# A change to a kernel

A Trainium2 kernel in Tile for eight cores. Each change is traced through the code before it is run; then its result is given, and at the end why.

## The inputs

From the reference program:

~~~python
kernel_name = 'mk_macaron_d1_jaxref_r8_aba1bb'
~~~

The reference program's inputs, by name, type and shape, before any split over the cores:

~~~text
L0_attn_x: bfloat16 [16, 256, 128]
L0_attn_w_q: bfloat16 [16, 128, 64]
L0_attn_w_k: bfloat16 [16, 128, 64]
L0_attn_w_v: bfloat16 [16, 128, 64]
L0_attn_w_o: bfloat16 [1024, 128]
L0_ffn_gate_weight: bfloat16 [8, 128]
L0_ffn_ln_gamma: bfloat16 [128]
L0_ffn_ln_beta: bfloat16 [128]
L0_ffn_wi: bfloat16 [8, 128, 512]
L0_ffn_wo: bfloat16 [8, 512, 128]
L0_ffn_conf_w1: bfloat16 [64, 128]
L0_ffn_conf_b1: bfloat16 [64]
L0_ffn_conf_w2: bfloat16 [1, 64]
L0_ffn_conf_b2: bfloat16 [1]
L0_ffn_comp_w: bfloat16 [1, 128]
L0_ffn_comp_b: bfloat16 [1]
~~~

## The kernel

This version passes the check below.

~~~python
import concourse.bass as bass
import concourse.tile as tile
from concourse import mybir
from concourse.masks import make_identity
F32 = mybir.dt.float32
BF = mybir.dt.bfloat16
F16 = mybir.dt.float16
ALU = mybir.AluOpType
ACTF = mybir.ActivationFunctionType
AX = mybir.AxisListType
EPS = 1e-5
NE = 8
CAP = 256
NSLOT = 1024
LIM = 128
RLO, RHI = 1e-30, 1e30
I32 = mybir.dt.int32
ALL = [list(range(8))]
def input_shard_spec():
    return {"L0_attn_x": (("core_a", "core_b", "hbm"), None, None)}
def kernel(tc, ins, outs):
    nc = tc.nc
    ins = {k: v[tuple(slice(None) for _ in v.shape)] for k, v in ins.items()}
    outs = [o[tuple(slice(None) for _ in o.shape)] for o in outs]
    V, S, T, G = nc.vector, nc.scalar, nc.tensor, nc.gpsimd
    with (
        tc.sbuf_pool(name="cst", bufs=1) as cst,
        tc.sbuf_pool(name="wk", bufs=1) as wk,
        tc.sbuf_pool(name="rot", bufs=2) as rot,
        tc.psum_pool(name="pa", bufs=2) as pa,
        tc.psum_pool(name="pb", bufs=4) as pb,
        tc.manual_schedule(engines={mybir.EngineType.PE, mybir.EngineType.Activation, mybir.EngineType.DVE}),
    ):
        def psA(dtype=F32, w=1024):
            return pa.tile([128, w], dtype, name="psA", tag="psA")
        def psB(dtype=F32, w=512):
            return pb.tile([128, w], dtype, name="psB", tag="psB")
        X = wk.tile([128, 4, 128], BF, name="X")
        gw = cst.tile([10, 128], BF, name="gw")
        nc.sync.dma_start(out=X[:].rearrange("p (b r) h -> p b r h", b=2),
                          in_=ins["L0_attn_x"].rearrange("b (p r) h -> p b r h", r=2))
        nc.scalar.dma_start(out=gw[0:8, :], in_=ins["L0_ffn_gate_weight"])
        nc.scalar.dma_start(out=gw[8:9, :], in_=ins["L0_ffn_ln_gamma"].rearrange("(o h) -> o h", o=1))
        nc.sync.dma_start(out=gw[9:10, :], in_=ins["L0_ffn_ln_beta"].rearrange("(o h) -> o h", o=1))
        WI = cst.tile([128, NE, 512], BF, name="WI")
        WO = cst.tile([128, NE, 4, 128], BF, name="WO")
        nc.sync.dma_start(out=WI[:], in_=ins["L0_ffn_wi"].rearrange("e h i -> h e i"))
        nc.sync.dma_start(out=WO[:], in_=ins["L0_ffn_wo"].rearrange("e (p c) h -> p e c h", c=4))
        WQ = cst.tile([128, 16, 64], BF, name="WQ")
        WK = cst.tile([128, 16, 64], BF, name="WK")
        WV = cst.tile([128, 16, 64], BF, name="WV")
        WP = cst.tile([128, 8, 128], BF, name="WP")
        nc.sync.dma_start(out=WQ[:], in_=ins["L0_attn_w_q"].rearrange("h d k -> d h k"))
        nc.sync.dma_start(out=WK[:], in_=ins["L0_attn_w_k"].rearrange("h d k -> d h k"))
        nc.sync.dma_start(out=WV[:], in_=ins["L0_attn_w_v"].rearrange("h d k -> d h k"))
        nc.sync.dma_start(out=WP[:], in_=ins["L0_attn_w_o"].rearrange("(c p) d -> p c d", p=128))
        WIv = WI[:].rearrange("h e (i c) -> h e i c", c=4)
        S.preload_act_table_set("natural_log_exp_and_others")
        ones = cst.tile([128, 512], BF, name="ones")
        V.memset(ones[:], 1.0)
        eps1 = cst.tile([128, 1], F32, name="eps1")
        V.memset(eps1[:], EPS)
        eps2 = cst.tile([128, 1], F32, name="eps2")
        V.memset(eps2[:], EPS * EPS)
        idb = cst.tile([128, 128], BF, name="idb")
        make_identity(nc, idb[:])
        tie = cst.tile([128, NE], F32, name="tie")
        G.iota(tie[:], pattern=[[1, NE]], base=0, channel_multiplier=0, allow_small_or_imprecise_dtypes=True)
        us = cst.tile([128, 128], BF, name="us")
        G.affine_select(out=us[:], in_=ones[:, 0:128], pattern=[[1, 128]], compare_op=ALU.is_gt, fill=0.0,
                        base=0, channel_multiplier=-1)
        ui = cst.tile([128, 128], BF, name="ui")
        G.affine_select(out=ui[:], in_=ones[:, 0:128], pattern=[[1, 128]], compare_op=ALU.is_ge, fill=0.0,
                        base=0, channel_multiplier=-1)
        class Moe:
            pass
        def warm(n, w=512):
            p = psB()
            for _ in range(n):
                T.matmul(p[:, 0:w], ones[:, 0:128], ones[:, 0:w], start=True, stop=True)
        def m_new(x, nm):
            M = Moe()
            M.x, M.nm = x, nm
            for f in ("st", "mv", "r", "nb", "xn", "xnT", "mx", "oh", "d", "rk", "slot", "base", "gk", "pl", "pr", "wt"):
                setattr(M, f, {})
            return M
        def tl(M, f, b, shape, dt=F32):
            if b in getattr(M, f):
                return getattr(M, f)[b]
            t = wk.tile(shape, dt, name=f"{M.nm}{f}{b}")
            getattr(M, f)[b] = t
            return t
        def m_stat(M, b, i):
            if i == 0:
                tl(M, "st", b, [128, 2, 6])
                tl(M, "mv", b, [128, 2, 2])
            V.bn_stats(out=M.st[b][:, i, :], in_=M.x[b][:, i, :])
            if i == 1:
                for k in range(2):
                    V.bn_aggr(out=M.mv[b][:, k, :], in_=M.st[b][:, k, :])
        def m_rs(M, b, two=True):
            w = 4 if two else 2
            a = wk.tile([128, w], F32, name=f"{M.nm}a{b}")
            if two:
                S.activation(a[:, 2:4], M.mv[b][:, :, 1], ACTF.Ln, scale=1.0 + EPS, bias=eps2[:])
            S.activation(a[:, 0:2], M.mv[b][:, :, 1], ACTF.Ln, bias=eps1[:])
            r = tl(M, "r", b, [128, w])
            S.activation(r[:], a[:], ACTF.Exp, scale=-0.5)
        def m_xn(M, b, engines):
            r, mv = M.r[b], M.mv[b]
            w = 2 if r.shape[1] == 4 else 0
            xn = tl(M, "xn", b, [128, 2, 128], BF)
            if "S" in engines:
                nb = tl(M, "nb", b, [128, 2])
                V.scalar_tensor_tensor(out=nb[:], in0=mv[:, :, 0], scalar=-1.0, in1=r[:, w:w + 2], op0=ALU.mult,
                                       op1=ALU.mult)
            for i in range(2):
                if engines[i] == "S":
                    S.activation(xn[:, i, :], M.x[b][:, i, :], ACTF.Identity, scale=r[:, w + i:w + i + 1],
                                 bias=nb[:, i:i + 1])
                else:
                    (V if engines[i] == "V" else G).tensor_scalar(
                        out=xn[:, i, :], in0=M.x[b][:, i, :], scalar1=mv[:, i, 0:1], scalar2=r[:, w + i:w + i + 1],
                        op0=ALU.subtract, op1=ALU.mult)
        def m_tr(M, b):
            pt = psB(BF, 1024)
            for i in range(2):
                T.transpose(pt[:, i * 128:(i + 1) * 128], M.xn[b][:, i, :], idb[:])
            xnT = tl(M, "xnT", b, [128, 256], BF)
            V.tensor_copy(xnT[:], pt[:, 0:256])
        def mm(o, l, rr, st=False, last=False):
            T.matmul(o, l, rr, start=st, stop=last, skip_group_check=True)
        def m_logit(M, b):
            pl = M.pl[b] = psB()
            for i, g in enumerate((bh, bl)):
                mm(pl[:, 0:16], ones[:, 0:128], g[:].rearrange("p j e -> p (j e)"), st=i == 0)
            for i in range(2):
                for g in (gh, gl):
                    mm(pl[:, 8 * i:8 * i + 8], M.xnT[b][:, i * 128:(i + 1) * 128], g[:], last=g is gl)
        def b8(t2):
            return t2.unsqueeze(2).to_broadcast([128, 2, 8])
        def be(t8):
            return t8.unsqueeze(1).to_broadcast([128, 2, 8])
        def m_top(M, b):
            L = M.pl[b][:, 0:16].rearrange("p (j e) -> p j e", j=2)
            mx = tl(M, "mx", b, [128, 2])
            V.tensor_reduce(out=mx[:], in_=L, axis=AX.X, op=ALU.max)
            oh = tl(M, "oh", b, [128, 2, 8], BF)
            V.tensor_tensor(out=oh[:], in0=L, in1=b8(mx[:]), op=ALU.is_ge)
            d = tl(M, "d", b, [128, 2, 8])
            V.tensor_tensor(out=d[:], in0=L, in1=b8(mx[:]), op=ALU.subtract)
        def m_rank(M, b):
            pr = M.pr[b] = psB()
            oh = M.oh[b]
            f = oh[:].rearrange("p j e -> p (j e)")
            mm(pr[:, 0:16], us[:], f, st=True)
            mm(pr[:, 0:8], us[:], oh[:, 1, :])
            mm(pr[:, 8:16], ui[:], oh[:, 0, :], last=b == 0)
            if b == 1:
                for q in range(2):
                    mm(pr[:, 0:16].rearrange("p (j e) -> p j e", j=2), ones[:, 0:128], be(M.oh[0][:, q, :]))
                for q in range(4):
                    mm(pr[:, 16:24], ones[:, 0:128], M.oh[q // 2][:, q % 2, :], last=q == 3)
        def m_slot(M, b):
            prv = M.pr[b][:, 0:16].rearrange("p (j e) -> p j e", j=2)
            ok = wk.tile([128, 2, 8], F32, name=f"{M.nm}ok{b}")
            V.scalar_tensor_tensor(out=ok[:], in0=prv, scalar=float(LIM), in1=M.oh[b][:], op0=ALU.is_lt, op1=ALU.mult)
            sl = wk.tile([128, 2, 8], F32, name=f"{M.nm}sl{b}")
            V.tensor_tensor(out=sl[:], in0=prv, in1=be(ebase[:]), op=ALU.add)
            V.tensor_tensor(out=sl[:], in0=sl[:], in1=ok[:], op=ALU.mult)
            slot = tl(M, "slot", b, [128, 2])
            V.tensor_reduce(out=slot[:], in_=sl[:], axis=AX.X, op=ALU.add)
            rk = tl(M, "rk", b, [128, 2, 8])
            V.tensor_copy(rk[:], prv)
        def m_base(M, b):
            hr = wk.tile([128, 2, 2], F32, name=f"{M.nm}hr{b}")
            G.tensor_scalar(out=hr[:, 0, :], in0=M.r[b][:, 0:2], scalar1=0.5, scalar2=1.0, op0=ALU.mult, op1=ALU.add)
            G.tensor_tensor(out=hr[:, 1, :], in0=M.mv[b][:, :, 0], in1=M.r[b][:, 0:2], op=ALU.mult)
            G.tensor_scalar(out=hr[:, 1, :], in0=hr[:, 1, :], scalar1=-0.5, scalar2=None, op0=ALU.mult)
            base = tl(M, "base", b, [128, 2, 128])
            for i in range(2):
                G.tensor_scalar(out=base[:, i, :], in0=M.x[b][:, i, :], scalar1=hr[:, 0, i:i + 1],
                                scalar2=hr[:, 1, i:i + 1], op0=ALU.mult, op1=ALU.add)
        def m_dsel(M, hf, j):
            V.tensor_scalar(out=M.D[:, hf, j, :], in0=iota[:, hf * 512:(hf + 1) * 512],
                            scalar1=M.slot[j // 2][:, j % 2:j % 2 + 1], scalar2=None, op0=ALU.is_equal)
        def second(M):
            r2 = wk.tile([128, 4, 8], F32, name="o_r2", tag="o_r2")
            for b in range(2):
                rb = r2[:, 2 * b:2 * b + 2, :]
                V.tensor_scalar(out=rb, in0=M.rk[b][:], scalar1=float(LIM - 1), scalar2=0.0, op0=ALU.subtract,
                                op1=ALU.max)
                V.tensor_tensor(out=rb, in0=rb, in1=M.oh[b][:], op=ALU.mult)
            with tc.For_i(0, NE, 1) as e:
                s2 = wk.tile([128, 4], F32, name="o_s2", tag="o_s2")
                V.tensor_copy(s2[:], r2[:, :, bass.ds(e, 1)].rearrange("p j o -> p (j o)"))
                D2 = wk.tile([128, 4, 128], BF, name="o_D2", tag="o_D2")
                p2 = psB()
                c2 = psB(BF, 1024)
                for j in range(4):
                    V.tensor_scalar(out=D2[:, j, :], in0=iota[:, 0:128], scalar1=s2[:, j:j + 1], scalar2=None,
                                    op0=ALU.is_equal)
                    T.matmul(p2[:, 0:128], M.xn[j // 2][:, j % 2, :], D2[:, j, :], start=j == 0, stop=j == 3)
                for j in range(4):
                    T.transpose(c2[:, j * 128:(j + 1) * 128], D2[:, j, :], idb[:])
                C2 = wk.tile([128, 512], BF, name="o_C2", tag="o_C2")
                V.tensor_copy(C2[:], c2[:, 0:512])
                X2 = wk.tile([128, 128], BF, name="o_X2", tag="o_X2")
                V.tensor_scalar(out=X2[:], in0=p2[:, 0:128], scalar1=gam, scalar2=bet, op0=ALU.mult, op1=ALU.add)
                wi2 = wk.tile([128, 512], BF, name="o_wi", tag="o_wi")
                V.tensor_copy(wi2[:], WI[:, bass.ds(e, 1), :].rearrange("h o i -> h (o i)"))
                wo2 = wk.tile([128, 4, 128], BF, name="o_wo", tag="o_wo")
                V.tensor_copy(wo2[:], WO[:, bass.ds(e, 1), :, :].rearrange("p o c h -> p (o c) h"))
                wi2v = wi2[:].rearrange("h (i c) -> h i c", c=4)
                h2 = psA()
                for c in range(4):
                    T.matmul(h2[:, c * 128:(c + 1) * 128], wi2v[:, :, c], X2[:], start=True, stop=True)
                H2 = wk.tile([128, 4, 128], BF, name="o_H2", tag="o_H2")
                S.activation(H2[:].rearrange("p c t -> p (c t)"), h2[:, 0:512], ACTF.Gelu)
                o2 = psB()
                for c in range(4):
                    T.matmul(o2[:, 0:128], H2[:, c, :], wo2[:, c, :], start=c == 0, stop=c == 3)
                e2 = wk.tile([128, 128], BF, name="o_e2", tag="o_e2")
                V.tensor_copy(e2[:], o2[:, 0:128])
                q2 = psA()
                for j in range(4):
                    T.matmul(q2[:, j * 128:(j + 1) * 128], C2[:, j * 128:(j + 1) * 128], e2[:], start=True, stop=True)
                for j in range(4):
                    V.scalar_tensor_tensor(out=M.base[j // 2][:, j % 2, :], in0=q2[:, j * 128:(j + 1) * 128],
                                           scalar=M.gk[j // 2][:, j % 2:j % 2 + 1], in1=M.base[j // 2][:, j % 2, :], op0=ALU.mult, op1=ALU.add)
        def m_alloc(M):
            M.D = wk.tile([128, 2, 4, 512], BF, name="D", tag="D")
            M.XT = wk.tile([128, NSLOT], BF, name="XT", tag="XT")
            M.C = wk.tile([128, NE, 512], BF, name="C", tag="C")
        def m_main(M, emit, done, pre=None, last=False):
            nm = M.nm
            D, XT, C = M.D, M.XT, M.C
            cnt = wk.tile([128, 8], F32, name=nm + "cnt")
            S.copy(cnt[:], M.pr[1][:, 16:24])
            every = wk.tile([128, 8, 8], F32, name=nm + "every")
            with tc.collective(replica_groups=ALL, shared_outs=[every[:]], sems=1) as cc:
                (rs,) = cc.sems
                cc.remote_dma_broadcast_einops(every[:], cnt[:], remote_sem=rs, repeat="R p e -> S p R e")
                cc.wait_inc(rs, 16, acquire=[every[:]])
            for b in range(2):
                S.activation(M.d[b][:], M.d[b][:], ACTF.Exp)
            S.preload_act_table(ACTF.Gelu)
            s16 = wk.tile([128, 4], F16, name=nm + "s16")
            for b in range(2):
                S.copy(s16[:, 2 * b:2 * b + 2], M.slot[b][:])
            pds = [psB(), psB()]
            def disp(hf, j):
                T.matmul(pds[hf][:], M.xn[j // 2][:, j % 2, :], D[:, hf, j, :], start=j == 0, stop=j == 3)
            phs, eos, pos = {}, {}, {}
            def ffn1(k):
                ph = phs[k] = psA()
                for a in range(2):
                    e = 2 * k + a
                    for c in range(4):
                        o = a * 512 + c * 128
                        T.matmul(ph[:, o:o + 128], WIv[:, e, :, c], XT[:, e * 128:(e + 1) * 128],
                                 start=True, stop=True)
            Hs = {}
            def gelu(k):
                H = Hs[k] = rot.tile([128, 2, 4, 128], BF, name="H")
                S.activation(H[:].rearrange("p a c t -> p (a c t)"), phs[k][:], ACTF.Gelu)
            def ffn2(k):
                po = pos[k] = psB()
                for a in range(2):
                    for c in range(4):
                        T.matmul(po[:, a * 128:(a + 1) * 128], Hs[k][:, a, c, :], WO[:, 2 * k + a, c, :],
                                 start=c == 0, stop=c == 3)
            def evac(k):
                eo = eos[k] = rot.tile([128, 256], BF, name="eo")
                V.tensor_copy(eo[:], pos[k][:, 0:256])
            def onehots(k):
                for e in (2 * k, 2 * k + 1):
                    V.tensor_scalar(out=C[:, e, :], in0=bc[:], scalar1=pidx[:, e:e + 1], scalar2=None, op0=ALU.is_equal)
            for j in range(4):
                if (0, j) not in done:
                    m_dsel(M, 0, j)
            for j in range(4):
                disp(0, j)
            S.activation(XT[:, 0:512], pds[0][:], ACTF.Identity, scale=gam, bias=bet)
            for j in range(4):
                if (1, j) not in done:
                    m_dsel(M, 1, j)
            for j in range(4):
                disp(1, j)
            V.tensor_scalar(out=XT[:, 512:1024], in0=pds[1][:], scalar1=gam, scalar2=bet, op0=ALU.mult, op1=ALU.add)
            pbc = psB(F16, 1024)
            for j in range(4):
                T.transpose(pbc[:, j * 128:(j + 1) * 128], s16[:, j:j + 1].to_broadcast([128, 128]), id16[:])
            bc = wk.tile([128, 512], F16, name=nm + "bc")
            V.tensor_copy(bc[:], pbc[:, 0:512])
            if pre:
                pre()
            ffn1(0)
            gelu(0)
            ffn1(1)
            gelu(1)
            onehots(0)
            m_base(M, 0)
            m_base(M, 1)
            ffn2(0)
            ffn1(2)
            gelu(2)
            evac(0)
            onehots(1)
            pc = psB()
            def comb(k):
                for a in range(2):
                    for j in range(4):
                        T.matmul(pc[:, j * 128:(j + 1) * 128], C[:, 2 * k + a, j * 128:(j + 1) * 128],
                                 eos[k][:, a * 128:(a + 1) * 128], start=(k == 0 and a == 0 and j == 0),
                                 stop=(k == 3 and a == 1), skip_group_check=True)
            ffn2(1)
            ffn1(3)
            gelu(3)
            comb(0)
            evac(1)
            onehots(2)
            sm = wk.tile([128, 4], F32, name=nm + "sm")
            off = wk.tile([128, 8], F32, name=nm + "off")
            em = wk.tile([128, 8, 8], F32, name=nm + "em")
            V.tensor_tensor(out=em[:], in0=every[:].rearrange("p r e -> p e r"),
                            in1=mask[:].unsqueeze(1).to_broadcast([128, 8, 8]), op=ALU.mult)
            for b in range(2):
                V.tensor_reduce(out=sm[:, 2 * b:2 * b + 2], in_=M.d[b][:], axis=AX.X, op=ALU.add)
            V.tensor_reduce(out=off[:], in_=em[:], axis=AX.X, op=ALU.add)
            wt = wk.tile([128, 4], F32, name=nm + "wt")
            V.reciprocal(wt[:], sm[:])
            ffn2(2)
            comb(1)
            evac(2)
            grs = {}
            for b in range(2):
                gr = grs[b] = wk.tile([128, 2, 8], F32, name=f"{nm}gr{b}")
                V.tensor_tensor(out=gr[:], in0=M.rk[b][:], in1=be(off[:]), op=ALU.add)
            cm = wk.tile([128, 1], F32, name=nm + "cm")
            V.tensor_reduce(out=cm[:], in_=cnt[:], axis=AX.X, op=ALU.max)
            for b in range(2):
                V.scalar_tensor_tensor(out=grs[b][:], in0=grs[b][:], scalar=float(CAP), in1=M.oh[b][:],
                                       op0=ALU.is_lt, op1=ALU.mult)
            onehots(3)
            for b in range(2):
                gk = tl(M, "gk", b, [128, 2])
                V.tensor_reduce(out=gk[:], in_=grs[b][:], axis=AX.X, op=ALU.add)
            flag = wk.tile([128, 1], I32, name=nm + "flag")
            V.tensor_scalar(out=flag[:], in0=cm[:], scalar1=float(LIM), scalar2=None, op0=ALU.is_gt)
            for b in range(2):
                V.scalar_tensor_tensor(out=M.gk[b][:], in0=M.gk[b][:], scalar=0.5, in1=wt[:, 2 * b:2 * b + 2],
                                       op0=ALU.mult, op1=ALU.mult)
            ffn2(3)
            comb(2)
            evac(3)
            comb(3)
            more = nc.values_load(flag[0:1, 0:1], min_val=0, max_val=1)
            with tc.If(more > 0):
                second(M)
            if not last:
                S.preload_act_table_set("natural_log_exp_and_others")
            for j in range(4):
                emit(j, pc[:, j * 128:(j + 1) * 128], M.gk[j // 2][:, j % 2:j % 2 + 1], M.base[j // 2][:, j % 2, :])
        M1 = m_new([X[:, 0:2, :], X[:, 2:4, :]], "m1")
        for j in range(4):
            m_stat(M1, j // 2, j % 2)
        pgw = psB(BF, 1024)
        T.transpose(pgw[:, 0:10], gw[:], idb[0:10, 0:10])
        gate10 = cst.tile([128, 10], F32, name="gate10")
        S.copy(gate10[:], pgw[:, 0:10])
        gate, gam, bet = gate10[:, 0:8], gate10[:, 8:9], gate10[:, 9:10]
        gg = cst.tile([128, 8], F32, name="gg")
        G.tensor_scalar(out=gg[:], in0=gate, scalar1=gam, scalar2=None, op0=ALU.mult)
        gh = cst.tile([128, 8], BF, name="gh")
        gl = cst.tile([128, 8], BF, name="gl")
        G.tensor_copy(gh[:], gg[:])
        G.tensor_tensor(out=gl[:], in0=gg[:], in1=gh[:], op=ALU.subtract)
        bg = cst.tile([128, 8], F32, name="bg")
        G.tensor_scalar(out=bg[:], in0=gate, scalar1=bet, scalar2=None, op0=ALU.mult)
        G.tensor_scalar(out=tie[:], in0=tie[:], scalar1=-(2.0 ** -24), scalar2=None, op0=ALU.mult)
        G.tensor_tensor(out=bg[:], in0=bg[:], in1=tie[:], op=ALU.add)
        bh = cst.tile([128, 2, 8], BF, name="bh")
        bl = cst.tile([128, 2, 8], BF, name="bl")
        bgb = bg[:].unsqueeze(1).to_broadcast([128, 2, 8])
        G.tensor_copy(bh[:], bgb)
        G.tensor_tensor(out=bl[:], in0=bgb, in1=bh[:], op=ALU.subtract)
        m_rs(M1, 0)
        m_rs(M1, 1)
        ebase = cst.tile([128, NE], F32, name="ebase")
        G.iota(ebase[:], pattern=[[128, NE]], base=1, channel_multiplier=0, allow_small_or_imprecise_dtypes=True)
        iota = cst.tile([128, NSLOT], F16, name="iota")
        G.iota(iota[:], pattern=[[1, NSLOT]], base=1, channel_multiplier=0, allow_small_or_imprecise_dtypes=True)
        id16 = cst.tile([128, 128], F16, name="id16")
        G.tensor_copy(id16[:], idb[:])
        pidx = cst.tile([128, NE], F32, name="pidx")
        G.iota(pidx[:], pattern=[[128, NE]], base=1, channel_multiplier=1, allow_small_or_imprecise_dtypes=True)
        mtab = cst.tile([128, 8, 8], F32, name="mtab")
        G.memset(mtab[:], 1.0)
        G.affine_select(out=mtab[:], in_=mtab[:], pattern=[[1, 8], [-1, 8]], compare_op=ALU.is_gt, fill=0.0,
                        base=0, channel_multiplier=0)
        vaug = wk.tile([128, 4, 16, 65], BF, name="vaug")
        G.memset(vaug[:, :, :, 64:65], 1.0)
        m_xn(M1, 0, "VS")
        m_xn(M1, 1, "VS")
        warm(6)
        m_tr(M1, 0)
        m_tr(M1, 1)
        warm(1)
        m_logit(M1, 0)
        m_logit(M1, 1)
        m_top(M1, 0)
        m_top(M1, 1)
        warm(1)
        m_rank(M1, 0)
        m_rank(M1, 1)
        warm(3)
        m_slot(M1, 0)
        m_slot(M1, 1)
        m_alloc(M1)
        pid = V.partition_id()
        mask = cst.tile([128, 8], F32, name="mask")
        x1 = [wk.tile([128, 2, 128], F32, name=f"x1{b}") for b in range(2)]
        A = m_new(x1, "at")
        def emit1(j, pcj, wkj, basej):
            b, i = divmod(j, 2)
            V.scalar_tensor_tensor(out=x1[b][:, i, :], in0=pcj, scalar=wkj, in1=basej, op0=ALU.mult, op1=ALU.add)
            m_stat(A, b, i)
            if i == 1:
                m_rs(A, b, two=False)
        m_main(M1, emit1, (), pre=lambda: V.tensor_copy(
            mask[:], mtab[:, bass.ds(pid, 1), :].rearrange("p a r -> p (a r)")))
        base2 = {}
        x2 = [wk.tile([128, 2, 128], F32, name=f"x2{b}") for b in range(2)]
        QK = wk.tile([128, 16, 512], BF, name="QK")
        wqf = WQ[:].rearrange("d h k -> d (h k)")
        wkf = WK[:].rearrange("d h k -> d (h k)")
        wvf = WV[:].rearrange("d h k -> d (h k)")
        def a_base(b):
            hr = wk.tile([128, 2, 2], F32, name=f"athr{b}")
            G.tensor_scalar(out=hr[:, 0, :], in0=A.r[b][:, 0:2], scalar1=1.0, scalar2=None, op0=ALU.add)
            G.tensor_tensor(out=hr[:, 1, :], in0=A.mv[b][:, :, 0], in1=A.r[b][:, 0:2], op=ALU.mult)
            G.tensor_scalar(out=hr[:, 1, :], in0=hr[:, 1, :], scalar1=-1.0, scalar2=None, op0=ALU.mult)
            bs = base2[b] = wk.tile([128, 2, 128], F32, name=f"base2{b}")
            for i in range(2):
                G.tensor_scalar(out=bs[:, i, :], in0=x1[b][:, i, :], scalar1=hr[:, 0, i:i + 1],
                                scalar2=hr[:, 1, i:i + 1], op0=ALU.mult, op1=ALU.add)
        def vproj(j, hf):
            p = psB()
            T.matmul(p[:], A.xnT[j // 2][:, (j % 2) * 128:(j % 2 + 1) * 128], wvf[:, hf * 512:(hf + 1) * 512],
                     start=True, stop=True)
            S.copy(vaug[:, j, hf * 8:(hf + 1) * 8, 0:64], p[:].rearrange("p (h k) -> p h k", h=8))
        def qkproj(u):
            b, hp = divmod(u, 8)
            p = psB()
            for i, w in enumerate((wqf, wkf)):
                T.matmul(p[:, i * 256:(i + 1) * 256], w[:, hp * 128:(hp + 1) * 128], A.xnT[b][:], start=True, stop=True)
            V.tensor_copy(QK[:, u, :], p[:])
        PTs, zns, zts, paccs = {}, {}, {}, {}
        rcs = wk.tile([128, 16, 4], F32, name="rcs")
        def score(u):
            ps = psA()
            for mi in range(2):
                for a in range(2):
                    T.matmul(ps[:, a * 512 + mi * 256:a * 512 + mi * 256 + 256],
                             QK[64 * a:64 * a + 64, u, 256 + mi * 128:256 + mi * 128 + 128],
                             QK[64 * a:64 * a + 64, u, 0:256], start=True, stop=True)
            PT = PTs[u] = rot.tile([128, 2, 2, 256], BF, name="PT", bufs=3)
            S.activation(PT[:].rearrange("p a m q -> p (a m q)"), ps[:], ACTF.Exp, scale=0.125)
        def pv(u):
            b, hp = divmod(u, 8)
            PT = PTs[u]
            pz = psB()
            for qt in range(2):
                for a in range(2):
                    o = (qt * 2 + a) * 65
                    for mi in range(2):
                        T.matmul(pz[:, o:o + 65], PT[:, a, mi, qt * 128:(qt + 1) * 128],
                                 vaug[:, 2 * b + mi, 2 * hp + a, :], start=mi == 0, stop=mi == 1)
            pzv = pz[:, 0:260].rearrange("p (g k) -> p g k", g=4)
            rc = rcs[:, u, :]
            V.reciprocal(rc, pzv[:, :, 64])
            if hp % 2 == 0:
                zns[u // 2] = rot.tile([128, 2, 256], BF, name="zn", bufs=3)
            V.tensor_tensor(out=zns[u // 2][:, :, (hp % 2) * 128:(hp % 2 + 1) * 128].rearrange(
                                "p q (a k) -> p q a k", a=2),
                            in0=pzv[:, :, 0:64].rearrange("p (q a) k -> p q a k", q=2),
                            in1=rc.rearrange("p (q a) -> p q a", q=2).unsqueeze(3).to_broadcast([128, 2, 2, 64]),
                            op=ALU.mult)
        def ztr(g):
            pzt = psB(BF, 1024)
            for qt in range(2):
                for c in range(2):
                    T.transpose(pzt[:, (qt * 2 + c) * 128:(qt * 2 + c + 1) * 128],
                                zns[g][:, qt, c * 128:(c + 1) * 128], idb[:])
            zT = zts[g] = rot.tile([128, 512], BF, name="zT", bufs=2)
            V.tensor_copy(zT[:], pzt[:, 0:512])
        def zproj(g):
            b, k = divmod(g, 4)
            if k == 0:
                paccs[b] = psB()
            po = paccs[b]
            for qt in range(2):
                for c in range(2):
                    mm(po[:, qt * 128:(qt + 1) * 128], zts[g][:, (qt * 2 + c) * 128:(qt * 2 + c + 1) * 128],
                       WP[:, 2 * k + c, :], st=k == 0 and c == 0 and qt == 0, last=k == 3 and c == 1)
        M3 = m_new(x2, "m3")
        def zout(b):
            for i in range(2):
                V.tensor_tensor(out=x2[b][:, i, :], in0=paccs[b][:, i * 128:(i + 1) * 128], in1=base2[b][:, i, :],
                                op=ALU.add)
        def attn_max():
            QKF = QK[:].rearrange("p u t -> p (u t)")
            VF = vaug[:].rearrange("p j h k -> p j (h k)")
            Z2 = wk.tile([128, 4, 1024], BF, name="g_Z")
            with tc.For_i(0, 8, 1) as hp:
                qk = wk.tile([128, 2, 512], BF, name="g_q", tag="g_q")
                vd = wk.tile([128, 4, 130], BF, name="g_v", tag="g_v")
                for b in range(2):
                    V.tensor_copy(qk[:, b, :], QKF[:, bass.ds(hp * 512 + b * 4096, 512)])
                V.tensor_copy(vd[:], VF[:, :, bass.ds(hp * 130, 130)])
                for b in range(2):
                    for a in range(2):
                        for qt in range(2):
                            p = slice(64 * a, 64 * a + 64)
                            ps = psB()
                            T.matmul(ps[:, 0:256], qk[p, b, qt * 128:qt * 128 + 128],
                                     qk[p, b, 256:512], start=True, stop=True)
                            nm = wk.tile([128, 1], F32, name="g_nm", tag="g_nm")
                            V.tensor_reduce(out=nm[:], in_=ps[:, 0:256], axis=AX.X, op=ALU.max)
                            V.tensor_scalar(out=nm[:], in0=nm[:], scalar1=-0.125, scalar2=None, op0=ALU.mult)
                            P = wk.tile([128, 256], BF, name="g_P", tag="g_P")
                            S.activation(P[:], ps[:, 0:256], ACTF.Exp, scale=0.125, bias=nm[:])
                            pt = psB(BF, 1024)
                            for mi in range(2):
                                T.transpose(pt[:, mi * 128:(mi + 1) * 128], P[:, mi * 128:(mi + 1) * 128], idb[:])
                            PT = wk.tile([128, 256], BF, name="g_PT", tag="g_PT")
                            V.tensor_copy(PT[:], pt[:, 0:256])
                            pz = psB()
                            for mi in range(2):
                                T.matmul(pz[:, 0:65], PT[:, mi * 128:(mi + 1) * 128],
                                         vd[:, 2 * b + mi, a * 65:a * 65 + 65],
                                         start=mi == 0, stop=mi == 1)
                            rc = wk.tile([128, 1], F32, name="g_rc", tag="g_rc")
                            V.reciprocal(rc[:], pz[:, 64:65])
                            V.tensor_scalar(out=Z2[:, 2 * b + qt, bass.ds(hp * 128 + a * 64, 64)],
                                            in0=pz[:, 0:64], scalar1=rc[:], scalar2=None, op0=ALU.mult)
            for j in range(4):
                zt = wk.tile([128, 1024], BF, name="g_zt", tag="g_zt")
                pt = psB(BF, 1024)
                for c in range(8):
                    T.transpose(pt[:, c * 128:(c + 1) * 128], Z2[:, j, c * 128:(c + 1) * 128], idb[:])
                V.tensor_copy(zt[:], pt[:])
                po = psB()
                for c in range(8):
                    T.matmul(po[:, 0:128], zt[:, c * 128:(c + 1) * 128], WP[:, c, :], start=c == 0, stop=c == 7)
                V.tensor_tensor(out=x2[j // 2][:, j % 2, :], in0=po[:, 0:128], in1=base2[j // 2][:, j % 2, :], op=ALU.add)
        m_xn(A, 0, "VS")
        warm(2)
        m_tr(A, 0)
        qkproj(0)
        qkproj(1)
        m_xn(A, 1, "GG")
        vproj(0, 0)
        score(0)
        vproj(1, 0)
        a_base(0)
        a_base(1)
        todo = {
            0: [lambda: vproj(0, 1)],
            1: [lambda: vproj(1, 1)],
            2: [lambda: m_tr(A, 1)],
            4: [lambda: vproj(2, 0)],
            5: [lambda: vproj(3, 0)],
            7: [lambda: vproj(2, 1)],
            8: [lambda: vproj(3, 1)],
            10: [lambda: zout(0), lambda: m_stat(M3, 0, 0), lambda: m_stat(M3, 0, 1)],
            11: [lambda: m_rs(M3, 0), lambda: m_xn(M3, 0, "GG"), lambda: m_base(M3, 0)],
            12: [lambda: m_tr(M3, 0)],
            13: [lambda: m_logit(M3, 0), lambda: m_top(M3, 0)],
            14: [lambda: m_rank(M3, 0), lambda: m_alloc(M3), lambda: m_slot(M3, 0)],
            15: [lambda: m_dsel(M3, 0, 0), lambda: m_dsel(M3, 0, 1)],
        }
        for u in range(16):
            if u + 1 < 16:
                score(u + 1)
            if u > 0:
                pv(u - 1)
            if u + 2 < 16:
                qkproj(u + 2)
            if u >= 3 and u % 2 == 1:
                ztr((u - 3) // 2)
            if u >= 4 and u % 2 == 0:
                zproj((u - 4) // 2)
            for f in todo.get(u, ()):
                f()
        pv(15)
        zproj(6)
        ztr(7)
        zproj(7)
        inr = wk.tile([128, 64], BF, name="inr")
        rcf = rcs[:].rearrange("p u g -> p (u g)")
        V.tensor_scalar(out=inr[:], in0=rcf, scalar1=RLO, scalar2=None, op0=ALU.is_ge)
        V.scalar_tensor_tensor(out=inr[:], in0=rcf, scalar=RHI, in1=inr[:], op0=ALU.is_le, op1=ALU.mult)
        pok = psB()
        T.matmul(pok[:, 0:64], ones[:, 0:128], inr[:], start=True, stop=True)
        lowest = wk.tile([128, 1], F32, name="lowest")
        V.tensor_reduce(out=lowest[:], in_=pok[:, 0:64], axis=AX.X, op=ALU.min)
        aflag = wk.tile([128, 1], I32, name="aflag")
        V.tensor_scalar(out=aflag[:], in0=lowest[:], scalar1=127.5, scalar2=None, op0=ALU.is_lt)
        zout(1)
        unsafe = nc.values_load(aflag[0:1, 0:1], min_val=0, max_val=1)
        again = [lambda: m_stat(M3, 0, 0), lambda: m_stat(M3, 0, 1), lambda: m_rs(M3, 0), lambda: m_xn(M3, 0, "GG"),
                 lambda: m_base(M3, 0), lambda: m_tr(M3, 0), lambda: m_logit(M3, 0), lambda: m_top(M3, 0),
                 lambda: m_rank(M3, 0), lambda: m_slot(M3, 0), lambda: m_dsel(M3, 0, 0), lambda: m_dsel(M3, 0, 1)]
        with tc.If(unsafe > 0):
            attn_max()
            for f in again:
                f()
        x3 = wk.tile([128, 4, 128], BF, name="x3")
        def emit3(j, pcj, wkj, basej):
            V.scalar_tensor_tensor(out=x3[:, j, :], in0=pcj, scalar=wkj, in1=basej, op0=ALU.mult, op1=ALU.add)
        m_stat(M3, 1, 0)
        m_stat(M3, 1, 1)
        m_rs(M3, 1)
        m_xn(M3, 1, "VS")
        warm(3)
        m_tr(M3, 1)
        warm(1)
        m_logit(M3, 1)
        m_top(M3, 1)
        warm(1)
        m_rank(M3, 1)
        warm(3)
        m_slot(M3, 1)
        m_main(M3, emit3, ((0, 0), (0, 1)), last=True)
        fin = wk.tile([128, 8, 512], BF, name="fin")
        with tc.collective(replica_groups=ALL, shared_outs=[fin[:]], sems=1) as cc:
            (rs,) = cc.sems
            cc.remote_dma_broadcast_einops(fin[:], x3[:].rearrange("p j h -> p (j h)"), remote_sem=rs,
                                           repeat="R p f -> S p R f")
            cc.wait_inc(rs, 16, acquire=[fin[:]])
        nc.sync.dma_start(out=outs[0].rearrange("(r b) (p a) h -> p r b (a h)", b=2, a=2),
                          in_=fin[:].rearrange("p r (b f) -> p r b f", b=2))
~~~

## The check

Each version is built for the chip and then run in the instruction-level simulator with its race detector on. The run must end, and the outputs must be finite and agree with the reference within bounds. A version can fail by a data race, a semaphore race, a deadlock, NaN or inf, wrong values, a read of memory that it has not written, or a refusal by the build. The simulator fills memory that was never written with NaN and refuses most reads of bytes that still belong to an earlier tile. Tile gives a tile its slot at its first write; tiles of one tag take their slots in the order in which the code first writes them, while other ready work may be reordered; a deadlock over slots is found when the kernel is built. The race detector takes semaphore waits and drains, with what follows from them, as order. Queue order serves between TensorE's matmuls and transposes, except in the row-tile case below; on another engine it does not order a compute instruction's write after an earlier compute instruction's read, whatever the distance. It also counts as data races, when nothing orders them, two engines on one PSUM bank and 32-partition quadrant, reads included; two matmuls from different row tiles of one tiling mode into one bank and quadrant; and two Pool instructions in which different Q7 cores both read or both write the same 16 partitions, the cores being counted from each operand's start partition. A wait on an engine's compute instruction covers its earlier compute instructions. Most reads of SBUF or PSUM bytes last written under another tensor's name are refused, padding included.

## Change 1, to the kernel above

~~~diff
--- before.py
+++ after.py
@@ -62,6 +62,7 @@
         V.memset(eps1[:], EPS)
         eps2 = cst.tile([128, 1], F32, name="eps2")
         V.memset(eps2[:], EPS * EPS)
+        pid = V.partition_id()
         idb = cst.tile([128, 128], BF, name="idb")
         make_identity(nc, idb[:])
         tie = cst.tile([128, NE], F32, name="tie")
@@ -217,11 +218,11 @@
                     T.matmul(h2[:, c * 128:(c + 1) * 128], wi2v[:, :, c], X2[:], start=True, stop=True)
                 H2 = wk.tile([128, 4, 128], BF, name="o_H2", tag="o_H2")
                 S.activation(H2[:].rearrange("p c t -> p (c t)"), h2[:, 0:512], ACTF.Gelu)
-                o2 = psB()
+                o2 = h2[:, 512:640]
                 for c in range(4):
-                    T.matmul(o2[:, 0:128], H2[:, c, :], wo2[:, c, :], start=c == 0, stop=c == 3)
+                    T.matmul(o2, H2[:, c, :], wo2[:, c, :], start=c == 0, stop=c == 3)
                 e2 = wk.tile([128, 128], BF, name="o_e2", tag="o_e2")
-                V.tensor_copy(e2[:], o2[:, 0:128])
+                V.tensor_copy(e2[:], o2)
                 q2 = psA()
                 for j in range(4):
                     T.matmul(q2[:, j * 128:(j + 1) * 128], C2[:, j * 128:(j + 1) * 128], e2[:], start=True, stop=True)
@@ -287,7 +288,11 @@
                     m_dsel(M, 1, j)
             for j in range(4):
                 disp(1, j)
+            ffn1(0)
+            gelu(0)
             V.tensor_scalar(out=XT[:, 512:1024], in0=pds[1][:], scalar1=gam, scalar2=bet, op0=ALU.mult, op1=ALU.add)
+            ffn1(1)
+            gelu(1)
             pbc = psB(F16, 1024)
             for j in range(4):
                 T.transpose(pbc[:, j * 128:(j + 1) * 128], s16[:, j:j + 1].to_broadcast([128, 128]), id16[:])
@@ -295,64 +300,60 @@
             V.tensor_copy(bc[:], pbc[:, 0:512])
             if pre:
                 pre()
-            ffn1(0)
-            gelu(0)
-            ffn1(1)
-            gelu(1)
             onehots(0)
             m_base(M, 0)
             m_base(M, 1)
-            ffn2(0)
             ffn1(2)
             gelu(2)
+            ffn2(0)
             evac(0)
             onehots(1)
-            pc = psB()
+            pcs = [psB(), psB()]
             def comb(k):
-                for a in range(2):
-                    for j in range(4):
-                        T.matmul(pc[:, j * 128:(j + 1) * 128], C[:, 2 * k + a, j * 128:(j + 1) * 128],
-                                 eos[k][:, a * 128:(a + 1) * 128], start=(k == 0 and a == 0 and j == 0),
+                for j in range(4):
+                    for a in range(2):
+                        i = j % 2
+                        T.matmul(pcs[j // 2][:, i * 128:(i + 1) * 128], C[:, 2 * k + a, j * 128:(j + 1) * 128],
+                                 eos[k][:, a * 128:(a + 1) * 128], start=(k == 0 and a == 0 and i == 0),
                                  stop=(k == 3 and a == 1), skip_group_check=True)
-            ffn2(1)
-            ffn1(3)
-            gelu(3)
-            comb(0)
-            evac(1)
-            onehots(2)
             sm = wk.tile([128, 4], F32, name=nm + "sm")
             off = wk.tile([128, 8], F32, name=nm + "off")
             em = wk.tile([128, 8, 8], F32, name=nm + "em")
+            wt = wk.tile([128, 4], F32, name=nm + "wt")
+            cm = wk.tile([128, 1], F32, name=nm + "cm")
+            flag = wk.tile([128, 1], I32, name=nm + "flag")
+            grs = [wk.tile([128, 2, 8], F32, name=f"{nm}gr{b}") for b in range(2)]
+            for b in range(2):
+                V.tensor_reduce(out=sm[:, 2 * b:2 * b + 2], in_=M.d[b][:], axis=AX.X, op=ALU.add)
+            V.tensor_reduce(out=cm[:], in_=cnt[:], axis=AX.X, op=ALU.max)
+            ffn1(3)
+            gelu(3)
+            ffn2(1)
+            comb(0)
             V.tensor_tensor(out=em[:], in0=every[:].rearrange("p r e -> p e r"),
                             in1=mask[:].unsqueeze(1).to_broadcast([128, 8, 8]), op=ALU.mult)
-            for b in range(2):
-                V.tensor_reduce(out=sm[:, 2 * b:2 * b + 2], in_=M.d[b][:], axis=AX.X, op=ALU.add)
+            V.reciprocal(wt[:], sm[:])
+            evac(1)
             V.tensor_reduce(out=off[:], in_=em[:], axis=AX.X, op=ALU.add)
-            wt = wk.tile([128, 4], F32, name=nm + "wt")
-            V.reciprocal(wt[:], sm[:])
+            V.tensor_scalar(out=flag[:], in0=cm[:], scalar1=float(LIM), scalar2=None, op0=ALU.is_gt)
+            onehots(2)
+            for b in range(2):
+                V.tensor_tensor(out=grs[b][:], in0=M.rk[b][:], in1=be(off[:]), op=ALU.add)
+            onehots(3)
+            for b in range(2):
+                V.scalar_tensor_tensor(out=grs[b][:], in0=grs[b][:], scalar=float(CAP), in1=M.oh[b][:],
+                                       op0=ALU.is_lt, op1=ALU.mult)
             ffn2(2)
             comb(1)
             evac(2)
-            grs = {}
-            for b in range(2):
-                gr = grs[b] = wk.tile([128, 2, 8], F32, name=f"{nm}gr{b}")
-                V.tensor_tensor(out=gr[:], in0=M.rk[b][:], in1=be(off[:]), op=ALU.add)
-            cm = wk.tile([128, 1], F32, name=nm + "cm")
-            V.tensor_reduce(out=cm[:], in_=cnt[:], axis=AX.X, op=ALU.max)
-            for b in range(2):
-                V.scalar_tensor_tensor(out=grs[b][:], in0=grs[b][:], scalar=float(CAP), in1=M.oh[b][:],
-                                       op0=ALU.is_lt, op1=ALU.mult)
-            onehots(3)
             for b in range(2):
                 gk = tl(M, "gk", b, [128, 2])
                 V.tensor_reduce(out=gk[:], in_=grs[b][:], axis=AX.X, op=ALU.add)
-            flag = wk.tile([128, 1], I32, name=nm + "flag")
-            V.tensor_scalar(out=flag[:], in0=cm[:], scalar1=float(LIM), scalar2=None, op0=ALU.is_gt)
             for b in range(2):
                 V.scalar_tensor_tensor(out=M.gk[b][:], in0=M.gk[b][:], scalar=0.5, in1=wt[:, 2 * b:2 * b + 2],
                                        op0=ALU.mult, op1=ALU.mult)
+            comb(2)
             ffn2(3)
-            comb(2)
             evac(3)
             comb(3)
             more = nc.values_load(flag[0:1, 0:1], min_val=0, max_val=1)
@@ -360,8 +361,9 @@
                 second(M)
             if not last:
                 S.preload_act_table_set("natural_log_exp_and_others")
-            for j in range(4):
-                emit(j, pc[:, j * 128:(j + 1) * 128], M.gk[j // 2][:, j % 2:j % 2 + 1], M.base[j // 2][:, j % 2, :])
+            for b in range(2):
+                for i in range(2):
+                    emit(2 * b + i, pcs[b][:, i * 128:(i + 1) * 128], M.gk[b][:, i:i + 1], M.base[b][:, i, :])
         M1 = m_new([X[:, 0:2, :], X[:, 2:4, :]], "m1")
         for j in range(4):
             m_stat(M1, j // 2, j % 2)
@@ -418,16 +420,18 @@
         m_slot(M1, 0)
         m_slot(M1, 1)
         m_alloc(M1)
-        pid = V.partition_id()
         mask = cst.tile([128, 8], F32, name="mask")
         x1 = [wk.tile([128, 2, 128], F32, name=f"x1{b}") for b in range(2)]
         A = m_new(x1, "at")
         def emit1(j, pcj, wkj, basej):
             b, i = divmod(j, 2)
             V.scalar_tensor_tensor(out=x1[b][:, i, :], in0=pcj, scalar=wkj, in1=basej, op0=ALU.mult, op1=ALU.add)
-            m_stat(A, b, i)
             if i == 1:
+                m_stat(A, b, 0)
+                m_stat(A, b, 1)
                 m_rs(A, b, two=False)
+                if b == 0:
+                    m_xn(A, 0, "VS")
         m_main(M1, emit1, (), pre=lambda: V.tensor_copy(
             mask[:], mtab[:, bass.ds(pid, 1), :].rearrange("p a r -> p (a r)")))
         base2 = {}
@@ -467,7 +471,7 @@
                              QK[64 * a:64 * a + 64, u, 0:256], start=True, stop=True)
             PT = PTs[u] = rot.tile([128, 2, 2, 256], BF, name="PT", bufs=3)
             S.activation(PT[:].rearrange("p a m q -> p (a m q)"), ps[:], ACTF.Exp, scale=0.125)
-        def pv(u):
+        def pv(u, mid=None):
             b, hp = divmod(u, 8)
             PT = PTs[u]
             pz = psB()
@@ -480,6 +484,8 @@
             pzv = pz[:, 0:260].rearrange("p (g k) -> p g k", g=4)
             rc = rcs[:, u, :]
             V.reciprocal(rc, pzv[:, :, 64])
+            if mid:
+                mid()
             if hp % 2 == 0:
                 zns[u // 2] = rot.tile([128, 2, 256], BF, name="zn", bufs=3)
             V.tensor_tensor(out=zns[u // 2][:, :, (hp % 2) * 128:(hp % 2 + 1) * 128].rearrange(
@@ -555,21 +561,21 @@
                 for c in range(8):
                     T.matmul(po[:, 0:128], zt[:, c * 128:(c + 1) * 128], WP[:, c, :], start=c == 0, stop=c == 7)
                 V.tensor_tensor(out=x2[j // 2][:, j % 2, :], in0=po[:, 0:128], in1=base2[j // 2][:, j % 2, :], op=ALU.add)
-        m_xn(A, 0, "VS")
+        m_xn(A, 1, "GG")
         warm(2)
         m_tr(A, 0)
         qkproj(0)
         qkproj(1)
-        m_xn(A, 1, "GG")
         vproj(0, 0)
         score(0)
         vproj(1, 0)
+        qkproj(2)
         a_base(0)
         a_base(1)
         todo = {
             0: [lambda: vproj(0, 1)],
             1: [lambda: vproj(1, 1)],
-            2: [lambda: m_tr(A, 1)],
+            3: [lambda: m_tr(A, 1)],
             4: [lambda: vproj(2, 0)],
             5: [lambda: vproj(3, 0)],
             7: [lambda: vproj(2, 1)],
@@ -584,12 +590,11 @@
         for u in range(16):
             if u + 1 < 16:
                 score(u + 1)
+            if u + 3 < 16:
+                qkproj(u + 3)
+            zt = (lambda: ztr((u - 3) // 2)) if u >= 3 and u % 2 == 1 else None
             if u > 0:
-                pv(u - 1)
-            if u + 2 < 16:
-                qkproj(u + 2)
-            if u >= 3 and u % 2 == 1:
-                ztr((u - 3) // 2)
+                pv(u - 1, zt)
             if u >= 4 and u % 2 == 0:
                 zproj((u - 4) // 2)
             for f in todo.get(u, ()):
~~~

### Trace

1. The hunks in order.
- `pid = V.partition_id()` moves to the top, a DVE register.
- `second`: `o2` becomes `h2[:, 512:640]`, one psB tile fewer and the other half of a psA tile.
- `m_main`: `ffn1(0)`, `gelu(0)`, `ffn1(1)`, `gelu(1)` move before `pbc`; `gelu(2)` and `gelu(3)` now precede `ffn2(0)` and `ffn2(1)` (tags H, psA, psB).
- `pc` splits into `pcs`, two psB tiles, and `comb` runs j outside a.
- The small reductions and `onehots(3)` move earlier.
- `emit` iterates over `pcs[b]`; `emit1` batches the stats and calls `m_xn(A, 0, "VS")`.
- `pv` takes `mid`, which places `ztr` between the reciprocal and the multiply.
- `qkproj` runs one step further ahead; `m_tr(A, 1)` goes from u=2 to u=3.

2. `pid`. Its only reader is the `pre` lambda, `mtab[:, bass.ds(pid, 1), :]`, a DVE copy run in the first `m_main` before any `tc.If` or `tc.For_i`. DVE still produces and uses it, earlier in the same stream. `mask` is filled by `pre()` before `em` reads it.

3. `o2` in `h2`. A psA tile is 1024 fp32 = 4096 bytes = two banks; columns 512:640 start the second bank and take 512 bytes. The Gelu reads `h2[:, 0:512]`, the first bank. The four o2 matmuls read H2, so they follow the Gelu; the first has `start=c == 0`, which clears only the second bank's bits. `V.tensor_copy(e2[:], o2)` reads written columns. h2 is released after e2, and q2 takes the other psA slot: two live at most, for two slots.

4. `ffn1(0)` before the second half of XT exists. It reads experts 0 and 1, `XT[:, 0:256]`; `ffn1(1)` reads `XT[:, 256:512]`. Both are written by `S.activation(XT[:, 0:512], ...)` earlier. `ffn1(2)` reads 512:768, after `V.tensor_scalar(out=XT[:, 512:1024]...`. No column is read before its writer.

5. H has two slots. Does `gelu(2)` before `ffn2(0)` close a cycle? H0 and H1 hold both slots, so gelu(2) on ScalarE waits for H0's last reader, `ffn2(0)`, which stands later in the code but on TensorE. TensorE's order is ffn1(0), ffn1(1), pbc transposes, ffn1(2), ffn2(0). ffn1(2) needs ph0's psA slot, freed by gelu(0). ffn2(0) needs H0, already written by gelu(0), and a psB slot. None of these needs gelu(2), so ffn2(0) runs and frees H0.
The second trip: gelu(3) needs H1, freed by ffn2(1); ffn1(3) needs ph1, freed by gelu(1); ffn2(1) needs gelu(1) and evac(0)'s release. ffn2(2) and ffn2(3) need gelu(2) and gelu(3), whose slots are free by then. Tiles of tag H are still first written as 0, 1, 2, 3, and other ready work may be placed meanwhile. No wait leads back to itself.

6. psB has four slots. In `m_main`: pds0, pds1 and pbc are three; pds0 ends at the ScalarE Identity, pds1 and pbc at DVE copies before onehots(0). pos0 ends at evac(0). Then pos1 from ffn2(1), and comb(0) first writes pcs0 and pcs1: three live. After evac(1), pos2; after evac(2), pos3; always three. The list creates the pcs tiles early, but a slot is given at first write.
In `second`, pcs0 and pcs1 stay live because emit reads them after the If; p2 and c2 make four. A fifth would have stuck, but o2 is no longer a psB tile. X2 and C2 release p2 and c2 inside each trip.

7. Accumulation flags. At k=0: j=0, a=0 has i=0, so start clears pcs0's bank; a=1 adds on columns 0:128. j=1 has i=1, no start: those columns' bits are clear, so a=0 overwrites and a=1 adds. j=2 has i=0, start in pcs1's own bank; j=3 as j=1. For k=1..3 no start, all add. The Trainium skill's PSUM page gives exactly this: start clears the whole bank's bits, and later groups in disjoint columns overwrite at clear bits. Each of the four groups gets eight expert terms.
`emit(2 * b + i, pcs[b][:, i * 128:(i + 1) * 128]...)` reads the matching columns.

8. Moved statistics. `sm` reads `M.d` after both Exp activations at the top of `m_main`; `cm` reads `cnt`, copied there too. `em` reads `every`, acquired in the collective after `wait_inc`; the broadcast reads only `cnt`, so no core must pass em before sending. `grs` follows `off`, its mask step follows `grs`, and `gk` follows both; `wt` precedes the last multiply; `flag` is written before `values_load`. `onehots(3)` writes its own rows of C, read by comb(3).

9. `emit1`. For j=1, both x1[0] rows are written; then stat, `m_rs(A, 0, two=False)` and m_xn with r width 2, so w=0. nb is made by DVE before ScalarE reads it. The removed later call leaves one writer of A.xn[0], and m_tr(A, 0) follows it. `m_xn(A, 1, "GG")` uses only SBUF operands, legal on GpSimd.

10. Attention loop. qkproj(0), (1), (2) come first; u=0 issues qkproj(3), u=5 issues qkproj(8), u=12 issues qkproj(15). score(u+1) reads rows already written. qkproj(8) reads xnT[1]: m_tr(A, 1) is at u=3, and vproj(2, 0) at u=4 follows it.
At u=3, pv(2, zt) runs ztr(0) on zns[0], finished by pv(0) and pv(1). At u=15, ztr(6) reads zns[6] from pv(12) and pv(13). The lambda is called in its own trip, so u is not stale. zproj(0) at u=4 follows ztr(0); zproj(6) after the loop follows ztr(6).

11. `mid` and slots. Could pzt wait for pz while DVE waits for pzt? pz is released only by the multiply after `mid()`, so pzt must get a slot while pz lives. Live are paccs[b], pz and at most qkproj's p, whose DVE copy comes before the reciprocal. That leaves a slot. zT has two: zT[g] needs zproj(g-2), issued at u=2g, before u=2g+3. zn has three, and the new one is first written after mid.

12. Weighing. Every moved read has its writer ahead of it, and no new SBUF buffer of size appears. The riskiest place is the H reuse of step 5, closed by ffn2(0) on TensorE needing only gelu(0); next is the exact four psB tiles in `second`, closed by `o2 = h2[:, 512:640]`. No fault was found, so the version is expected to pass, with the remaining doubt on slot handling in the build.

Verdict before the run: it passes the check (chance of passing: 83 in 100).

### Result

The version passed the check.

## Why change 1 passed

A near version deadlocked:

~~~text
concourse.bass_interp.DeadlockException: Deadlock detected!
Tile psB_547 (needed by I-526, BassTileConditionalBlock from kernel.py::360) is waiting for a slot of tag 'psB' (without tag= or offset=, a tile's tag is its name) of pool 'pb' (bufs=4); only 2 of that tag's slots are held (by psB_405, psB_406), but this control-flow block can't start until as many are free as its body uses.
If the tiles on a line above must be live at the same time, raise bufs= for their tag or give some of them another tag.
Core 0, ins I-592, InstLoadActFuncSet from kernel.py::363 deadlocked waiting for instruction I-526, BassTileConditionalBlock from kernel.py::360 to start in instruction I-592
[cut]
~~~

From that version to this one:

~~~diff
--- before.py
+++ after.py
@@ -219,9 +219,9 @@
                 H2 = wk.tile([128, 4, 128], BF, name="o_H2", tag="o_H2")
                 S.activation(H2[:].rearrange("p c t -> p (c t)"), h2[:, 0:512], ACTF.Gelu)
-                o2 = psB()
+                o2 = h2[:, 512:640]
                 for c in range(4):
-                    T.matmul(o2[:, 0:128], H2[:, c, :], wo2[:, c, :], start=c == 0, stop=c == 3)
+                    T.matmul(o2, H2[:, c, :], wo2[:, c, :], start=c == 0, stop=c == 3)
                 e2 = wk.tile([128, 128], BF, name="o_e2", tag="o_e2")
-                V.tensor_copy(e2[:], o2[:, 0:128])
+                V.tensor_copy(e2[:], o2)
                 q2 = psA()
                 for j in range(4):
~~~

The tightest place is tag `psB` (four slots) at `with tc.If(more > 0): second(M)`. `pcs = [psB(), psB()]` is read by `emit` after that block, so both tiles stay held across it. The body of `second` then takes `p2` and `c2`, which makes four.

The line that keeps this right is `o2 = h2[:, 512:640]`: it puts the third result in the unused second bank of a `psA` tile.

The near version had `o2 = psB()`. Its message says that only 2 slots are held, by psB_405 and psB_406 (likely the two `pcs` tiles), and that the control-flow block "can't start until as many are free as its body uses". Two are free. `p2`, `c2` and `o2` ask for three; the message does not print that count, but two free slots were too few and the body has no other `psB` tile. Inside the body `X2` and `C2` read `p2` and `c2` before `o2` is written, but the message's rule asks for the slots before the block starts. The later `emit` cannot free `pcs` first, so the block never starts; by the message the table load I-592 waits for that block, I-526, to start.

The kernel before the change had one `pc`, so `psB()` for `o2` made exactly four. Tile found the deadlock at build, so nothing reached a chip.

The trace in hindsight. The forecast was right. Step 6 decided it: `pcs0` and `pcs1` live across the If, `p2` and `c2` making four, and `o2` taken off the tag. Its "A fifth would have stuck" holds, but it gave no rule for it; the message supplies one, that the block needs its slots free before it starts.

Step 5 is false in "ffn2(1) needs gelu(1) and evac(0)'s release": `pds0` and `pds1` have been read before then, since `ffn1(2)` stands earlier on TensorE and reads the second half of `XT`, so `pos1` can take a slot while `pos0` is live.

Step 6's "always three" is too low: `ffn2(2)` stands before `comb(1)` on TensorE and does not need `evac(1)`, so `pos1` and `pos2` can be live beside the two `pcs` tiles, which is four and still fits. Step 11's "at most qkproj's p" leaves out the `p` of `vproj`, which may still await its ScalarE copy: at u=5 that is one, which with `paccs[b]` and `pz` makes three, so a slot still remains for `pzt` once qkproj's `p` has had its DVE copy, which comes before the reciprocal; at u=9 it may be those of both `vproj(2, 1)` and `vproj(3, 1)`, which makes four, but their ScalarE copies do not wait for `pzt` and free a slot.

The result settles the H reuse of step 5, the slots of step 11 and the doubt on slot handling in step 12 for this build.

To carry over. When a PSUM tile that is read after a `tc.If` is split in two, add the tiles held across the block to those its body takes from the same tag, and compare the sum with `bufs`; by the message the body's slots must be free before the block starts.
